# A change to a kernel

A Trainium2 kernel in Tile for eight cores. Each change is traced through the code before it is run; then its result is given, and at the end why.

## The inputs

From the reference program:

~~~python
kernel_name = 'mk_cond_seq_d1_seqx_r4_10689e'
~~~

The reference program's inputs, by name, type and shape, before any split over the cores:

~~~text
x: bfloat16 [128, 64, 256]
cond_1024: bfloat16 [128, 256]
L0_cond_norm1_g: bfloat16 [256]
L0_cond_norm1_b: bfloat16 [256]
L0_cond_Wq: bfloat16 [256, 256]
L0_cond_Wk: bfloat16 [256, 256]
L0_cond_Wv: bfloat16 [256, 256]
L0_cond_Wo: bfloat16 [256, 256]
L0_cond_norm2_g: bfloat16 [256]
L0_cond_norm2_b: bfloat16 [256]
L0_cond_W1: bfloat16 [256, 1024]
L0_cond_W2: bfloat16 [1024, 256]
L0_cond_ada_W: bfloat16 [256, 1536]
L0_cond_ada_b: bfloat16 [1536]
~~~

## The kernel

This version passes the check below. Parts that the changes do not touch are left out, as marked.

~~~python
import ml_dtypes
import numpy as np
import concourse.bass as bass
import concourse.tile as tile
from concourse import mybir
from concourse.libnrt import ArmIdentity
from concourse.replica_groups import get_dma_mask_from_physical
ACT = mybir.ActivationFunctionType
ALU = mybir.AluOpType
F32 = mybir.dt.float32
BF = mybir.dt.bfloat16
ET = mybir.EngineType
# ... lines 13 to 18 left out
def _tables():
    n = np.arange(64, dtype=np.float64)
    f = 1.0 / 10000.0 ** (np.arange(0, 16, 2, dtype=np.float64) / 16)
    cos = np.cos(np.outer(f, n))
    sin = np.sin(np.outer(f, n))
    cos16 = np.concatenate([cos, cos], 0)
    sin16 = np.repeat(sin, 2, axis=0)
    tq = np.concatenate([cos16, sin16], 0)
    rope = np.stack([np.tile(tq, (4, 1)), np.tile(cos16, (8, 1)), np.tile(sin16, (8, 1))], 1)
    rot = np.zeros((16, 16))
# ... lines 29 to 31 left out
    exp = np.zeros((128, 4, 128))
    for half in range(2):
        for r in range(4):
            s = slice(16 * (4 * half + r), 16 * (4 * half + r) + 16)
            top, bot = slice(32 * r, 32 * r + 16), slice(32 * r + 16, 32 * r + 32)
            exp[s, half, top] = np.eye(16)
            exp[s, half, bot] = rot
            exp[s, 2 + half, top] = rot.T
            exp[s, 2 + half, bot] = np.eye(16)
    ones = np.zeros((128, 2, 32))
    ones[:, 0, 0:16] = 1.0
    ones[:, 1, 16:32] = 1.0
    mats = np.concatenate([exp.reshape(128, 512), np.eye(128), ones.reshape(128, 64), rope.reshape(128, 192)], 1)
    return np.ascontiguousarray(mats.astype(np.float32)).astype(ml_dtypes.bfloat16)
LIFT = 20.0
def kernel(tc: tile.TileContext, ins: dict, outs: list) -> None:
# ... lines 48 to 50 left out
    of = out[:, :, :].rearrange("b n c -> (b n) c").rearrange("(r t p) c -> r p t c", p=128, r=8)
# ... lines 52 to 54 left out
    with ExitStack() as es:
        sb = es.enter_context(tc.sbuf_pool(name="sb", bufs=1))
        wk = es.enter_context(tc.sbuf_pool(name="wk", bufs=3))
        dr = es.enter_context(tc.tile_pool(name="dr", bufs=1, space=bass.MemoryType.DRAM))
        ps = es.enter_context(tc.psum_pool(name="ps", bufs=1))
        bufs = {"pj": 2, "S": 2, "pv": 2, "tp": 1, "yp": 1}
        def one(name, tag="pj", dt=F32):
            return ps.tile([128, 512 if dt == F32 else 1024], dt, name=name, tag=tag, bufs=bufs[tag])
        def wview(name):
            return W[name][:, :].rearrange("(k p) c -> p k c", p=128)
        x = [sb.tile([128, 2, 256], BF, name=f"x{s}") for s in range(4)]
        cond = sb.tile([16, 256], BF, name="cond")
        vecs = sb.tile([20, 128], BF, name="vecs")
        adab_r = sb.tile([1, 4, 256], BF, name="adab_r")
        gb2 = sb.tile([16, 2, 256], BF, name="gb2")
        adaw_m = sb.tile([128, 2, 512], BF, name="adaw_m")
        adaw_r = sb.tile([128, 2, 4, 256], BF, name="adaw_r")
        consts = sb.tile([128, 896], BF, name="consts_sb")
        wq = sb.tile([128, 2, 256], BF, name="wq")
        wk_ = sb.tile([128, 2, 256], BF, name="wk_")
        wv = sb.tile([128, 2, 256], BF, name="wv")
        wo = sb.tile([128, 2, 256], BF, name="wo")
        w1 = sb.tile([128, 2, 1024], BF, name="w1")
        w2 = sb.tile([128, 8, 256], BF, name="w2")
        adaw = wview("ada_W")
        adab = W["ada_b"][:].rearrange("(r c) -> r c", c=128)
        adab1 = W["ada_b"][:].rearrange("(r c) -> r c", r=1)
        nc.scalar.preload_act_table_set("natural_log_exp_and_others")
        nc.sync.dma_start(cond[:], ins["cond_1024"][:, :])
        nc.scalar.dma_start(consts[:, 512:640], consts_d[:, 512:640])
        nc.sync.dma_start(x[0][:], xf[:, 0:2, :])
        nc.sync.dma_start(adaw_m[:], adaw[:, :, 0:512])
        nc.scalar.dma_start(x[1][:], xf[:, 2:4, :])
        nc.scalar.dma_start(vecs[0:12, :], adab)
        for i, nm in enumerate(["norm1_g", "norm1_b"]):
            nc.gpsimd.dma_start(vecs[12 + 2 * i : 14 + 2 * i, :], W[nm][:].rearrange("(r c) -> r c", c=128))
        nc.sync.dma_start(wk_[:], wview("Wk"))
        nc.sync.dma_start(wq[:], wview("Wq"))
        nc.sync.dma_start(consts[:, 0:512], consts_d[:, 0:512])
        nc.sync.dma_start(consts[:, 640:896], consts_d[:, 640:896])
        nc.sync.dma_start(wv[:], wview("Wv"))
        nc.sync.dma_start(x[2][:], xf[:, 4:6, :])
        nc.sync.dma_start(x[3][:], xf[:, 6:8, :])
        for k in range(2):
            nc.sync.dma_start(adaw_r[:, k, 0, :], adaw[:, k, 512:768])
            nc.sync.dma_start(adaw_r[:, k, 1:4, :].rearrange("p a c -> p (a c)"), adaw[:, k, 768:1536])
        for i, nm in enumerate(["norm2_g", "norm2_b"]):
            nc.sync.dma_start(gb2[:, i, :], W[nm][:].rearrange("(r c) -> r c", r=1).broadcast_to([16, 256]))
        nc.sync.dma_start(adab_r[:, 0:1, :], adab1[:, 512:768].rearrange("r (a c) -> r a c", a=1))
        nc.sync.dma_start(adab_r[:, 1:4, :], adab1[:, 768:1536].rearrange("r (a c) -> r a c", a=3))
        nc.sync.dma_start(wo[:], wview("Wo"))
        nc.sync.dma_start(w1[:], wview("W1"))
        nc.sync.dma_start(w2[:], wview("W2"))
        expm = [consts[:, 128 * i : 128 * i + 128] for i in range(4)]
        ident = consts[:, 512:640]
        onesm = consts[:, 640:704].rearrange("p (e c) -> p e c", e=2)
        rope_t = consts[:, 704:896].rearrange("p (k n) -> p k n", k=3)
        wqd = sb.tile([128, 2, 16, 2, 16], BF, name="wqd")
        xnT = [sb.tile([128, 2, 512], BF, name=f"xnT{g}") for g in range(2)]
        qx = [sb.tile([128, 4, 512], BF, name=f"qx{g}") for g in range(2)]
        kx = [sb.tile([128, 4, 512], BF, name=f"kx{g}") for g in range(2)]
        kcs = [sb.tile([128, 2, 2, 512], BF, name=f"kcs{g}") for g in range(2)]
        vst = [sb.tile([128, 16, 32], BF, name=f"vst{t}") for t in range(8)]
        attnT = [sb.tile([128, 2, 256], BF, name=f"attnT{s}") for s in range(4)]
        x1 = [sb.tile([128, 2, 256], BF, name=f"x1{s}") for s in range(4)]
        xn2T = [sb.tile([128, 2, 256], BF, name=f"xn2T{s}") for s in range(4)]
        hT = [sb.tile([128, 8, 256], BF, name=f"hT{s}") for s in range(4)]
        ych = [sb.tile([128, 2, 256], BF, name=f"y{s}") for s in range(4)]
        gate = [sb.tile([128, 8, 256], BF, name=f"gate{i}") for i in range(4)]
        recv = [sb.tile([128, 7, 2, 256], BF, name=f"recv{s}") for s in range(4)]
        modA = sb.tile([128, 2, 16], F32, name="modA")
        modB = sb.tile([128, 2, 16], F32, name="modB")
        ones1 = sb.tile([1, 16], BF, name="ones1")
        mhalf = sb.tile([128, 2], F32, name="mhalf")
        lift = sb.tile([128, 1], F32, name="lift")
        epsc = sb.tile([128, 1], F32, name="epsc")
        mv2 = sb.tile([128, 8, 2], F32, name="mv2")
        nc.gpsimd.memset(epsc[:], 1e-5)
        nc.gpsimd.memset(lift[:], LIFT)
        nc.gpsimd.memset(ones1[:], 1.0)
        nc.gpsimd.memset(mhalf[:], -0.5)
        for t in range(8):
            nc.gpsimd.memset(vst[t][:], 0.0)
        sg = sb.tile([128, 32], F32, name="sg")
        siluT = sb.tile([128, 2, 16], BF, name="siluT")
# ... lines 140 to 145 stand in the diff
                nc.tensor.transpose(tp[:, 16 * k : 16 * k + 16], cond[:, 128 * k : 128 * k + 128], ident[0:16, 0:16])
            nc.scalar.activation(sg[:], tp[:, 0:32], ACT.Exp, scale=-1.0)
            nc.vector.tensor_scalar(sg[:], sg[:], 1.0, None, op0=ALU.add)
            nc.vector.reciprocal(sg[:], sg[:])
            nc.vector.tensor_tensor(siluT[:].rearrange("p k b -> p (k b)"), sg[:], tp[:, 0:32], op=ALU.mult)
        def vec():
            tp = one("tp_v", "yp", BF)
            nc.tensor.transpose(tp[:, 0:16], vecs[0:16, :], ident[0:16, 0:16])
            nc.scalar.copy(vecT[:, 0:16], tp[:, 0:16])
        def mod():
            mp = one("mod")
            mpv = mp[:, 0:64].rearrange("p (k b) -> p k b", k=4)
            for m in range(4):
                for k in range(2):
                    nc.tensor.matmul(mpv[:, m, :], adaw_m[:, k, 128 * m : 128 * m + 128], siluT[:, k, :], start=(k == 0), stop=(k == 1))
            bc = lambda c: vecT[:, c : c + 2, None].broadcast_to([128, 2, 16])
            nc.vector.tensor_tensor(mt[:], mpv, vecT[:, 0:4, None].broadcast_to([128, 4, 16]), op=ALU.add)
            nc.vector.scalar_tensor_tensor(modA[:], mt[:, 2:4], 1.0, bc(12), op0=ALU.add, op1=ALU.mult)
            nc.vector.scalar_tensor_tensor(tmpb[:], mt[:, 2:4], 1.0, bc(14), op0=ALU.add, op1=ALU.mult)
            nc.vector.tensor_tensor(modB[:], tmpb[:], mt[:, 0:2], op=ALU.add)
        def rows():
            gp = [one("gatep", "pv") for _ in range(2)]
            gv = [gp[a // 2][0:16, 256 * (a % 2) : 256 * (a % 2) + 256] for a in range(4)]
            for h in range(2):
# ... lines 170 to 182 stand in the diff
                src = gd[:, i, :].rearrange("(t b) c -> b t c", b=2)
                for b in range(2):
                    nc.sync.dma_start(gate[i][64 * b : 64 * b + 64], src[b : b + 1].broadcast_to([64, 8, 256]))
        xh1 = {}
        def stat1(s):
            st = wk.tile([128, 2, 6], F32, name="st1")
            mv = wk.tile([128, 2, 2], F32, name="mv1", bufs=4)
            rs = wk.tile([128, 2], F32, name="rs1", bufs=4)
            for i in range(2):
                nc.vector.bn_stats(st[:, i, :], x[s][:, i, :])
                nc.vector.bn_aggr(mv[:, i, :], st[:, i, :])
            xh1[s] = (mv, rs)
        def rstd1(s):
            mv, rs = xh1[s]
            nc.scalar.activation(rs[:], mv[:, :, 1], ACT.Ln, bias=epsc[:])
            nc.scalar.activation(rs[:], rs[:], ACT.Exp, scale=-0.5)
        def hat1(s):
            mv, rs = xh1[s]
            xh = wk.tile([128, 2, 256], BF, name="xh1")
            for i in range(2):
                nc.vector.tensor_scalar(xh[:, i, :], x[s][:, i, :], mv[:, i, 0:1], rs[:, i : i + 1], op0=ALU.subtract, op1=ALU.mult)
            xh1[s] = xh
        def htr1(s):
            xh = xh1[s]
            tpp = one("tp1", "yp" if s % 2 else "tp", BF)
            for k in range(2):
                for i in range(2):
                    o = 256 * k + 128 * i
                    nc.tensor.transpose(tpp[:, o : o + 128], xh[:, i, 128 * k : 128 * k + 128], ident)
            xh1[s] = tpp
        def modl1(s):
            tpp = xh1[s]
            g = s // 2
            nk = 1 if s == 0 else 2
            ks = slice(0, nk)
            tv = tpp[:, 0 : 256 * nk].rearrange("p (k b n) -> p k b n", k=nk, n=64)
            bco = lambda m: m[:, ks, 4 * s : 4 * s + 4, None].broadcast_to([128, nk, 4, 64])
            t1 = wk.tile([128, 2, 4, 64], BF, name="t1")
            dst = xnT[g][:, :, 256 * (s % 2) : 256 * (s % 2) + 256]
            nc.vector.tensor_tensor(t1[:, ks], tv, bco(modA), op=ALU.mult)
            nc.vector.tensor_tensor(dst[:, ks].rearrange("p k (b n) -> p k b n", n=64), t1[:, ks], bco(modB), op=ALU.add)
            if nk == 1:
                for b in range(4):
                    c = 4 * s + b
                    nc.scalar.activation(dst[:, 1, 64 * b : 64 * b + 64], tpp[:, 256 + 64 * b : 320 + 64 * b], ACT.Identity, scale=modA[:, 1, c : c + 1], bias=modB[:, 1, c : c + 1])
        def b64(ap):
# ... lines 229 to 264 stand in the diff
                for u in (-1, 0, 1):
                    for e in range(2):
                        for j in range(4):
                            h = 8 * mf + 2 * j + e
                            cols = slice(32 * j, 32 * j + 32)
                            for b in range(2):
# ... lines 271 to 323 stand in the diff
                for m in range(4):
                    rows = slice(32 * r, 32 * r + 32)
                    nc.tensor.matmul(Sv[:, m, :], qs[rows, m, :], ks[rows, m, :], start=True, stop=True, tile_position=(32 * r, 0))
                mx = wk.tile([128, 4], F32, name="mx", bufs=1)
                sm = wk.tile([128, 4, 64], F32, name="sm", bufs=1)
                for b in range(2):
                    hs = slice(64 * b, 64 * b + 64)
                    nc.vector.tensor_reduce(mx[hs], Sv[hs, :, hs], axis=mybir.AxisListType.X, op=ALU.max)
                    nc.vector.tensor_tensor(sm[hs], Sv[hs, :, hs], mx[hs, :, None].broadcast_to([64, 4, 64]), op=ALU.subtract)
                nc.scalar.activation(sm[:], sm[:], ACT.Exp, scale=0.25)
                nc.vector.tensor_reduce(mx[:], sm[:], axis=mybir.AxisListType.X, op=ALU.add)
                nc.vector.reciprocal(mx[:], mx[:])
                for b in range(2):
                    hs = slice(64 * b, 64 * b + 64)
                    nc.vector.tensor_tensor(pn[hs, r, :, hs], sm[hs], mx[hs, :, None].broadcast_to([64, 4, 64]), op=ALU.mult)
                tq = one("tq", "tp", BF)
                for m in range(4):
                    nc.tensor.transpose(tq[:, 128 * m : 128 * m + 128], pn[:, r, m, :], ident)
                nc.vector.tensor_copy(pt[:, r].rearrange("p m n -> p (m n)"), tq[:, 0:512])
            p = one("pv", "pv")
            for mf in range(2):
                for j in range(4):
                    for e in range(2):
# ... lines 347 to 359 stand in the diff
        def lnA(xi, mv):
            U = xi.shape[1]
            st = wk.tile([128, 2, 6], F32, name="st2")
            rs = wk.tile([128, 2], F32, name="rs2")
# ... lines 364 to 371 stand in the diff
            xh = wk.tile([128, 2, 256], BF, name="xh2")
            for i in range(U):
                nc.vector.tensor_scalar(xh[:, i, :], xi[:, i, :], mv[:, i, 0:1], rs[:, i : i + 1], op0=ALU.subtract, op1=ALU.mult)
            xm = wk.tile([128, 2, 256], BF, name="xm2")
            nc.vector.tensor_tensor(xm[:, 0:U], xh[:, 0:U], ga, op=ALU.mult)
# ... lines 377 to 392 stand in the diff
            for j in range(per):
# ... lines 394 to 425 stand in the diff
            p = one("warm", "S")
            for _ in range(n):
# ... lines 428 to 436 stand in the diff
                table[name](*[int(a) for a in args.split(",") if a])
        for d in range(2):
# ... lines 439 to 466 stand in the diff
                stages[f"g{i}"] = [128, 1, 256]
            outs_ = {"x1": [128, 1, 256], "xn": [128, 2, 128], "y": [128, 1, 256]}
            dm = {n: dr.tile([8] + sh, BF, name=f"d_{n}") for n, sh in stages.items()}
            om = {n: dr.tile([8] + sh, BF, name=f"d_{n}") for n, sh in outs_.items()}
            for c in range(8):
                s, u = c // 2, c % 2
                g, o = s // 2, 256 * (s % 2) + 128 * u
                src = {
                    "q": qx[g][:, :, o : o + 128],
                    "k": kx[g][:, :, o : o + 128],
                    "v": vst[c][:],
                    "x": x[s][:, u : u + 1, :],
                }
                for i in range(4):
                    src[f"g{i}"] = gate[i][:, c : c + 1, :]
                for n, ap in src.items():
                    nc.sync.dma_start(dm[n][c], ap)
            t = {n: sb.tile(sh, BF, name=f"s_{n}") for n, sh in stages.items()}
            to = {n: sb.tile(sh, BF, name=f"so_{n}") for n, sh in outs_.items()}
            at = sb.tile([128, 2, 128], BF, name="s_at")
            hs = sb.tile([128, 8, 128], BF, name="s_h")
            pn = sb.tile([128, 4, 4, 128], BF, name="s_pn")
            mvs = sb.tile([128, 1, 2], F32, name="s_mv")
            nc.gpsimd.memset(pn[:].rearrange("p r m n -> p (r m n)"), 0.0)
            with tc.For_i(0, 8) as c:
# ... lines 492 to 503 stand in the diff
                s, u = c // 2, c % 2
# ... lines 505 to 514 stand in the diff
        ids = [ArmIdentity(k, n=NARM) for k in range(NARM)]
        phys = {a.logical: a.pa for a in ids}
        with tc.collective(replica_groups=[list(range(8))], shared_outs=[r[:] for r in recv], sems=4) as cc:
            def ship(chunks):
                for arm in tc.SwitchCoreId([ET.Pool, ET.SP], n=NARM):
                    base = arm.logical - arm.logical % 8
                    me = arm.logical % 8
                    if me:
                        tgt = phys[base]
                        mask = get_dma_mask_from_physical(arm.pa.phys, tgt.phys)
                        for s in chunks:
                            cc.remote_dma(recv[s][:, me - 1], ych[s][:], remote_sem=cc.sems[s], pid=tgt.pnc, routing_id=tgt.rid, dma_engine_mask=mask)
                    else:
                        cc.wait_entry_barrier(synchronizes=[recv[s][:] for s in chunks])
                        n = sum(bin(get_dma_mask_from_physical(phys[base + r].phys, arm.pa.phys)).count("1") for r in range(1, 8))
                        for s in chunks:
                            cc.wait_inc(cc.sems[s], n, acquire=[recv[s][:]])
                        for s in chunks:
                            nc.sync.dma_start(of[0, :, 2 * s : 2 * s + 2, :], ych[s][:])
# ... lines 534 to 540 stand in the diff
~~~

## The check

Each version is built for the chip and then run in the instruction-level simulator with its race detector on. The run must end, and the outputs must be finite and agree with the reference within bounds. A version can fail by a data race, a semaphore race, a deadlock, NaN or inf, wrong values, a read of memory that it has not written, or a refusal by the build. The simulator fills memory that was never written with NaN and refuses most reads of bytes that still belong to an earlier tile. Tile gives a tile its slot at its first write; tiles of one tag take their slots in the order in which the code first writes them, while other ready work may be reordered; a deadlock over slots is found when the kernel is built.

## Change 1, to the kernel above

~~~diff
--- before.py
+++ after.py
@@ -140,6 +140,8 @@
         vecT = sb.tile([128, 20], F32, name="vecT")
         mt = sb.tile([128, 4, 16], F32, name="modT")
         tmpb = sb.tile([128, 2, 16], F32, name="modt")
+        T = {}
+        gs = sb.tile([16, 4, 256], BF, name="gs")
         def silu():
             tp = one("tp_c", "tp", BF)
             for k in range(2):
@@ -170,13 +172,18 @@
                 for k in range(2):
                     nc.tensor.matmul(gp[h][0:16, :], siluT[:, k, :], adaw_r[:, k, 2 * h : 2 * h + 2, :].rearrange("p a c -> p (a c)"), start=(k == 0), stop=False)
                 nc.tensor.matmul(gp[h][0:16, :], ones1[:], adab_r[:, 2 * h : 2 * h + 2, :].rearrange("p a c -> p (a c)"), start=False, stop=True)
-            gs = sb.tile([16, 4, 256], BF, name="gs")
+            T["rows"] = gv
+        def rowsA():
+            gv = T["rows"]
+            nc.scalar.mul(gs[:, 0, :], gv[0], float(np.exp(-LIFT)))
+            nc.scalar.copy(gs[:, 3, :], gv[3])
+        def rowsD():
+            gv = T["rows"]
             tb = sb.tile([16, 256], F32, name="tb")
-            nc.scalar.mul(gs[:, 0, :], gv[0], float(np.exp(-LIFT)))
             nc.vector.scalar_tensor_tensor(gs[:, 1, :], gv[2], 1.0, gb2[:, 0, :], op0=ALU.add, op1=ALU.mult)
             nc.vector.scalar_tensor_tensor(tb[:], gv[2], 1.0, gb2[:, 1, :], op0=ALU.add, op1=ALU.mult)
             nc.vector.tensor_tensor(gs[:, 2, :], tb[:], gv[1], op=ALU.add)
-            nc.scalar.copy(gs[:, 3, :], gv[3])
+        def rowsS():
             gd = dr.tile([16, 4, 256], BF, name="gd")
             nc.sync.dma_start(gd[:], gs[:])
             for i in range(4):
@@ -229,36 +236,49 @@
             return ap.rearrange("p (b n) -> p b n", n=64)
         def rt(k):
             return rope_t[:, k : k + 1, :].broadcast_to([128, 8, 64])
-        def kproj(g, m):
-            p = one("kp")
+        def kpP(g, m):
+            p = T["kp", g, m] = one("kp")
             for k in range(2):
                 nc.tensor.matmul(p[:], wk_[:, k, 128 * m : 128 * m + 128], xnT[g][:, k, :], start=(k == 0), stop=(k == 1))
+        def kpD(g, m):
             for c in range(2):
-                nc.vector.tensor_tensor(b64(kcs[g][:, m, c, :]), b64(p[:]), rt(1 + c), op=ALU.mult)
-        def qproj(g, m):
-            p = one("qp")
+                nc.vector.tensor_tensor(b64(kcs[g][:, m, c, :]), b64(T["kp", g, m][:]), rt(1 + c), op=ALU.mult)
+        def evac(key):
+            e = wk.tile([128, 512], BF, name="pe", bufs=4)
+            nc.scalar.copy(e[:], T[key][:])
+            T[key] = e
+        def kpA(g, m):
+            evac(("kp", g, m))
+        def qpA(g, m):
+            evac(("qp", g, m))
+        def qpP(g, m):
+            p = T["qp", g, m] = one("qp")
             for k in range(2):
                 lw = wqd[:, k, 4 * m : 4 * m + 4].rearrange("p h d c -> p (h d c)")
                 nc.tensor.matmul(p[:], lw, xnT[g][:, k, :], start=(k == 0), stop=(k == 1))
-            nc.vector.tensor_tensor(b64(qx[g][:, m, :]), b64(p[:]), rt(0), op=ALU.mult)
-        def kexp(g, m):
-            p = one("kxp", ("S", "pv")[m % 2] if g == 0 else "pj")
+        def qpD(g, m):
+            nc.vector.tensor_tensor(b64(qx[g][:, m, :]), b64(T["qp", g, m][:]), rt(0), op=ALU.mult)
+        def kxP(g, m):
+            p = T["kx", g, m] = one("kxp", ("S", "pv")[m % 2] if g == 0 else "pj")
             for c in range(2):
                 nc.tensor.matmul(p[:], expm[2 * c + m % 2], kcs[g][:, m // 2, c, :], start=(c == 0), stop=(c == 1))
-            nc.scalar.copy(kx[g][:, m, :], p[:])
-        def vproj(g, i):
-            p = one("vp")
+        def kxA(g, m):
+            nc.scalar.copy(kx[g][:, m, :], T["kx", g, m][:])
+        def vpP(g, i):
+            p = T["vp", g, i] = one("vp")
             for u in range(2):
                 o = 256 * i + 128 * u
                 for k in range(2):
                     nc.tensor.matmul(p[:, 256 * u : 256 * u + 256], xnT[g][:, k, o : o + 128], wv[:, k, :], start=(k == 0), stop=(k == 1))
+        def vpA(g, i):
+            p = T["vp", g, i]
             for u in range(2):
                 nc.scalar.copy(vst[4 * g + 2 * i + u][:, :, 0:16], p[:, 256 * u : 256 * u + 256].rearrange("p (h c) -> p h c", c=16))
         exps = []
         def vblock(v, h):
             f = v[:].rearrange("p h c -> p (h c)")
             return f[:, 32 * h - 16 * (h % 2) : 32 * h - 16 * (h % 2) + 32]
-        def pv_mm(vs, pt):
+        def pv_mm(vs, pt, o):
             res = [one("pv", "pv") for _ in range(2)]
             pvs = [p[:].rearrange("p (k m u n) -> p k m u n", k=2, m=2, u=2) for p in res]
             for mf in range(2):
@@ -271,53 +291,59 @@
                                 rows = slice(64 * b, 64 * b + 64)
                                 kw = dict(start=(e == 0), stop=(e == 1), skip_group_check=True, tile_position=(64 * b, 32 * j))
                                 if u < 0:
-                                    nc.tensor.matmul(pvs[b][cols, 1, mf], onesm[rows, e, :], pt[rows, h % 4, h // 4], **kw)
+                                    nc.tensor.matmul(pvs[b][cols, 1, mf], onesm[rows, e, :], pt[rows, h // 4, h % 4, o : o + 2], **kw)
                                 else:
-                                    nc.tensor.matmul(pvs[b][cols, 0, mf, u, :], vblock(vs[u], h)[rows], pt[rows, h % 4, h // 4, u, :], **kw)
+                                    nc.tensor.matmul(pvs[b][cols, 0, mf, u, :], vblock(vs[u], h)[rows], pt[rows, h // 4, h % 4, o + u, :], **kw)
             return res
         def av(t):
             return t[:].rearrange("p m (u b n) -> p b m u n", u=2, b=2)
         pts = {}
-        def score(s, rp):
-            g = s // 2
-            o = 256 * (s % 2)
-            if rp == 0:
-                pts[s] = wk.tile([128, 4, 4, 2, 64], BF, name="pt", bufs=2)
-            pt = pts[s]
-            if True:
-                Ss = [one("S", "S") for _ in range(2)]
-                for m in range(4):
-                    for u in range(2):
-                        for b in range(2):
-                            for rr in range(2):
-                                r = 2 * rp + rr
-                                c = o + 128 * u + 64 * b
-                                Sv = Ss[rr][:].rearrange("p (m u n) -> p m u n", m=4, u=2)
-                                nc.tensor.matmul(
-                                    Sv[64 * b : 64 * b + 64, m, u, :],
-                                    kx[g][32 * r : 32 * r + 32, m, c : c + 64],
-                                    qx[g][32 * r : 32 * r + 32, m, c : c + 64],
-                                    start=True,
-                                    stop=True,
-                                    skip_group_check=True,
-                                )
-                for rr in range(2):
-                    exps.append(nc.scalar.activation(pt[:, 2 * rp + rr].rearrange("p m u n -> p (m u n)"), Ss[rr][:], ACT.Exp, scale=0.25))
+        def SP(g, kind, rp):
+            Ss = T["S", g, kind, rp] = [one("S", "S") for _ in range(2)]
+            ms, us = (range(2 * kind, 2 * kind + 2), range(4)) if kind < 2 else (range(4), range(2 * kind - 4, 2 * kind - 2))
+            for i, m in enumerate(ms):
+                for j, u in enumerate(us):
+                    for b in range(2):
+                        for rr in range(2):
+                            r, c = 2 * rp + rr, 128 * u + 64 * b
+                            rows, f = slice(32 * r, 32 * r + 32), 64 * (len(us) * i + j)
+                            nc.tensor.matmul(
+                                Ss[rr][64 * b : 64 * b + 64, f : f + 64],
+                                kx[g][rows, m, c : c + 64],
+                                qx[g][rows, m, c : c + 64],
+                                start=True,
+                                stop=True,
+                                skip_group_check=True,
+                            )
+        def SA(g, kind, rp):
+            if g not in pts:
+                pts[g] = wk.tile([128, 4, 4, 4, 64], BF, name="ptg", bufs=2)
+            for rr in range(2):
+                r = 2 * rp + rr
+                if kind < 2:
+                    dst = pts[g][:, 2 * kind : 2 * kind + 2, r]
+                else:
+                    dst = pts[g][:, :, r, 2 * kind - 4 : 2 * kind - 2]
+                src = T["S", g, kind, rp][rr][:].rearrange("p (m u n) -> p m u n", m=dst.shape[1], n=64)
+                exps.append(nc.scalar.activation(dst.rearrange("p m u n -> p m (u n)"), src.rearrange("p m u n -> p m (u n)"), ACT.Exp, scale=0.25))
         zs = {}
-        def valP(s):
+        def vPP(s):
+            T["pv", s] = pv_mm(vst[2 * s : 2 * s + 2], pts[s // 2], 2 * (s % 2))
+        def vPA(s):
             zs[s] = []
-            for b, p in enumerate(pv_mm(vst[2 * s : 2 * s + 2], pts[s])):
+            for p in T["pv", s]:
                 rz = wk.tile([128, 256], F32, name="rz", bufs=4)
                 nc.scalar.activation(rz[:], p[:, 256:512], ACT.Ln)
+                zs[s].append((p, rz))
+            for p, rz in zs[s]:
                 exps.append(nc.scalar.activation(rz[:], rz[:], ACT.Exp, scale=-1.0, bias=lift[:]))
-                zs[s].append((p, rz))
-        def valD(s):
+        def vD(s):
             for b, (p, rz) in enumerate(zs[s]):
                 nc.vector.tensor_tensor(av(attnT[s])[:, b], b4(p[:, 0:256]), b4(rz[:]), op=ALU.mult)
         def b4(ap):
             return ap.rearrange("p (m u n) -> p m u n", m=2, u=2)
         def attn_safe(qs, ks, vs, pn, dst):
-            pt = wk.tile([128, 4, 4, 128], BF, name="pt", bufs=2)
+            pt = wk.tile([128, 4, 4, 4, 64], BF, name="ptg", bufs=2)[:, 0:2].rearrange("p a r u n -> p (a r u n)").rearrange("p (r m n) -> p r m n", r=4, m=4)
             for r in range(4):
                 S = one("S", "S")
                 Sv = S[:].rearrange("p (m n) -> p m n", m=4)
@@ -347,13 +373,15 @@
                         h = 8 * mf + 2 * j + e
                         nc.tensor.matmul(p[32 * j : 32 * j + 32, 128 * mf : 128 * mf + 128], vblock(vs, h), pt[:, h % 4, h // 4, :], start=(e == 0), stop=(e == 1), skip_group_check=True, tile_position=(0, 32 * j))
             nc.vector.tensor_scalar(dst[:].rearrange("p m n -> p (m n)"), p[:, 0:256], float(np.exp(LIFT)), None, op0=ALU.mult)
-        def wo_res(at, g0, xin, xo, eng):
-            U = xo.shape[1]
+        def wo_mm(at, U):
             p = one("yp", "yp")
             pv = p[:, 0 : 256 * U].rearrange("p (u c) -> p u c", u=U)
             for u in range(U):
                 for k in range(2):
                     nc.tensor.matmul(pv[:, u, :], at[:, k, 128 * u : 128 * u + 128], wo[:, k, :], start=(k == 0), stop=(k == 1))
+            return pv
+        def wo_add(pv, g0, xin, xo, eng):
+            U = xo.shape[1]
             tmp = wk.tile([128, 2, 256], BF, name="yt")
             nc.vector.tensor_tensor(tmp[:, 0:U], pv, g0, op=ALU.mult)
             eng.tensor_tensor(xo[:], tmp[:, 0:U], xin[:], op=ALU.add)
@@ -364,8 +392,7 @@
             for i in range(U):
                 nc.vector.bn_stats(st[:, i, :], xi[:, i, :])
                 nc.vector.bn_aggr(mv[:, i, :], st[:, i, :])
-            nc.gpsimd.tensor_scalar(rs[:, 0:U], mv[:, :, 1], 1e-5, None, op0=ALU.add)
-            nc.gpsimd.tensor_tensor(rs[:, 0:U], rs[:, 0:U], mhalf[:, 0:U], op=ALU.pow)
+            nc.gpsimd.tensor_scalar(rs[:, 0:U], mv[:, :, 1], 1e-5, -0.5, op0=ALU.add, op1=ALU.pow)
             return rs
         def lnD(xi, mv, rs, ga, gb):
             U = xi.shape[1]
@@ -377,16 +404,18 @@
             xo = wk.tile([128, 2, 256], BF, name="xo2")
             nc.vector.tensor_tensor(xo[:, 0:U], xm[:, 0:U], gb, op=ALU.add)
             return xo
-        def lnP(xo, dst):
-            U = dst.shape[2] // 128
+        def lnP(xo, U):
             tpp = one("tp2", "tp", BF)
             for k in range(2):
                 for i in range(U):
                     o = 128 * (U * k + i)
                     nc.tensor.transpose(tpp[:, o : o + 128], xo[:, i, 128 * k : 128 * k + 128], ident)
+            return tpp
+        def lnT(tpp, dst):
+            U = dst.shape[2] // 128
             nc.scalar.copy(dst[:].rearrange("p k n -> p (k n)"), tpp[:, 0 : 256 * U])
         gelus = []
-        def up(xn, h, jp):
+        def up(xn, jp):
             w = xn.shape[2]
             per = 512 // w
             hp = one("hp", "pv" if jp % 2 else "S")
@@ -394,32 +423,60 @@
                 for k in range(2):
                     c = 128 * (per * jp + j)
                     nc.tensor.matmul(hp[:, w * j : w * j + w], w1[:, k, c : c + 128], xn[:, k, :], start=(k == 0), stop=(k == 1))
+            return hp
+        def act(hp, h, jp):
+            per = 512 // h.shape[2]
             gelus.append(nc.scalar.activation(h[:, per * jp : per * jp + per, :].rearrange("p j n -> p (j n)"), hp[:], ACT.Gelu))
-        def down(xr, h, g3, dst):
-            U = dst.shape[1]
+        def down(h, U):
             p = one("op")
             pv = p[:, 0 : 256 * U].rearrange("p (u c) -> p u c", u=U)
             for u in range(U):
                 for j in range(8):
                     nc.tensor.matmul(pv[:, u, :], h[:, j, 128 * u : 128 * u + 128], w2[:, j, :], start=(j == 0), stop=(j == 7))
+            return pv
+        def fin(pv, xr, g3, dst):
+            U = dst.shape[1]
             tmp = wk.tile([128, 2, 256], BF, name="ot")
             nc.vector.tensor_tensor(tmp[:, 0:U], pv, g3, op=ALU.mult)
             nc.vector.tensor_tensor(dst[:], tmp[:, 0:U], xr[:], op=ALU.add)
         def gt(i, s):
             return gate[i][:, 2 * s : 2 * s + 2, :]
-        def back(s):
-            wo_res(attnT[s], gt(0, s), x[s], x1[s], nc.vector if s == 3 else nc.gpsimd)
+        def woP(s):
+            T["wo", s] = wo_mm(attnT[s], 2)
+        def woD(s):
+            wo_add(T["wo", s], gt(0, s), x[s], x1[s], nc.vector)
         ln = {}
-        def l2A(s):
+        def lA(s):
             ln[s] = lnA(x1[s], mv2[:, 2 * s : 2 * s + 2, :])
-        def l2D(s):
+        def lD(s):
             ln[s] = lnD(x1[s], mv2[:, 2 * s : 2 * s + 2, :], ln[s], gt(1, s), gt(2, s))
-        def l2P(s):
-            lnP(ln[s], xn2T[s])
-        def hid(s, jp):
-            up(xn2T[s], hT[s], jp)
-        def ffn2(s):
-            down(x1[s], hT[s], gt(3, s), ych[s])
+        def lP(s):
+            T["ln", s] = lnP(ln[s], 2)
+        def lT(s):
+            lnT(T["ln", s], xn2T[s])
+        def hP(s, jp):
+            T["h", s, jp] = up(xn2T[s], jp)
+        def hA(s, jp):
+            act(T["h", s, jp], hT[s], jp)
+        def fP(s):
+            T["f", s] = down(hT[s], 2)
+        def fD(s):
+            fin(T["f", s], x1[s], gt(3, s), ych[s])
+        zz = sb.tile([128, 8], BF, name="zz")
+        onec = sb.tile([128, 1], BF, name="onec")
+        fl = sb.tile([1, 8], F32, name="fl")
+        fs = sb.tile([1, 1], F32, name="fs")
+        fi = sb.tile([1, 1], mybir.dt.int32, name="fi")
+        nc.gpsimd.memset(onec[:], 1.0)
+        def gZ():
+            nc.vector.tensor_scalar(zz[:], mv2[:, :, 1], 0.0, None, op0=ALU.mult)
+        def gP():
+            p = T["flag"] = one("flag", "yp")
+            nc.tensor.matmul(p[0:1, 0:8], onec[:], zz[:], start=True, stop=True)
+        def gD():
+            nc.vector.tensor_scalar(fl[:], T["flag"][0:1, 0:8], 1.0, None, op0=ALU.is_lt)
+            nc.vector.tensor_reduce(fs[:], fl[:], axis=mybir.AxisListType.X, op=ALU.add)
+            nc.vector.tensor_copy(fi[:], fs[:])
         warm_in = sb.tile([128, 512], BF, name="warm_in")
         nc.vector.memset(warm_in[:], 0.5)
         def warm(n):
@@ -428,9 +485,11 @@
                 nc.tensor.matmul(p[:], warm_in[:, 0:128], warm_in[:], start=True, stop=True)
         def run(seq):
             table = {
-                "st": stat1, "rs": rstd1, "hx": hat1, "ht": htr1, "mo": modl1, "kp": kproj, "qp": qproj, "kx": kexp, "vp": vproj,
-                "S": score, "vP": valP, "vD": valD, "wo": back, "lA": l2A, "lD": l2D, "lP": l2P, "h": hid, "f": ffn2,
-                "silu": silu, "w": warm, "vec": vec, "mod": mod, "rows": rows,
+                "st": stat1, "rs": rstd1, "hx": hat1, "ht": htr1, "mo": modl1, "silu": silu, "w": warm, "vec": vec, "mod": mod,
+                "rows": rows, "rowsA": rowsA, "rowsD": rowsD, "rowsS": rowsS, "gZ": gZ, "gP": gP, "gD": gD,
+                "kpP": kpP, "kpA": kpA, "kpD": kpD, "qpP": qpP, "qpA": qpA, "qpD": qpD, "kxP": kxP, "kxA": kxA, "vpP": vpP, "vpA": vpA,
+                "SP": SP, "SA": SA, "vPP": vPP, "vPA": vPA, "vD": vD, "woP": woP, "woD": woD,
+                "lA": lA, "lD": lD, "lP": lP, "lT": lT, "hP": hP, "hA": hA, "fP": fP, "fD": fD,
             }
             for item in seq.split():
                 name, _, args = item.partition(":")
@@ -439,28 +498,17 @@
             nc.gpsimd.tensor_copy(wqd[:, :, :, d, :], wq[:].rearrange("p k (h c) -> p k h c", c=16))
         with tc.manual_schedule(engines={ET.PE, ET.Activation, ET.DVE}):
             run(
-                "w:4 st:0 silu rs:0 w:4 vec hx:0 ht:0 st:1 rs:1 mod mo:0 w:5 hx:1 st:2 ht:1 w:4 mo:1 rs:2 "
-                "kp:0,0 kp:0,1 qp:0,0 kx:0,0 kx:0,1 qp:0,1 kx:0,2 kx:0,3 qp:0,2 qp:0,3 "
-                "S:0,0 st:3 rs:3 hx:2 hx:3 vp:0,0 vp:0,1 ht:2 ht:3 S:0,1 mo:2 mo:3 rows "
-                "kp:1,0 kp:1,1 S:1,0 vP:0 qp:1,0 kx:1,0 S:1,1 qp:1,1 kx:1,1 vD:0 qp:1,2 kx:1,2 vP:1 qp:1,3 kx:1,3 vp:1,0 wo:0 vp:1,1 "
-                "S:2,0 vD:1 wo:1 S:2,1 lA:0 S:3,0 vP:2 lA:1 lD:0 S:3,1 vD:2 vP:3 lP:0 wo:2 lD:1 lP:1 vD:3 "
-                "h:0,0 h:0,2 wo:3 h:0,1 h:0,3 lA:2 lD:2 lA:3 lP:2 h:1,0 h:1,1 f:0 lD:3 h:1,2 lP:3 h:1,3 "
+                "w:4 st:0 silu rs:0 w:4 vec hx:0 ht:0 st:1 rs:1 mod mo:0 w:5 hx:1 ht:1 w:4 mo:1 kpP:0,0 kpD:0,0 qpP:0,0 kpP:0,1 qpA:0,0 "
+                "qpD:0,0 kxP:0,0 kxA:0,0 kxP:0,1 kxA:0,1 qpP:0,1 qpA:0,1 qpD:0,1 SP:0,0,0 SA:0,0,0 SP:0,0,1 SA:0,0,1 kpA:0,1 kpD:0,1 "
+                "qpP:0,2 qpP:0,3 qpA:0,2 qpD:0,2 qpA:0,3 qpD:0,3 kxP:0,2 kxA:0,2 kxP:0,3 kxA:0,3 SP:0,1,0 SA:0,1,0 SP:0,1,1 SA:0,1,1 "
+                "vpP:0,0 vpA:0,0 vpP:0,1 vpA:0,1 vPP:0 vPA:0 vD:0 rows rowsA rowsD rowsS vPP:1 vPA:1 vD:1 st:2 rs:2 hx:2 ht:2 mo:2 st:3 "
+                "rs:3 hx:3 ht:3 mo:3 kpP:1,0 kpD:1,0 qpP:1,0 qpD:1,0 kxP:1,0 kxA:1,0 kxP:1,1 kxA:1,1 qpP:1,1 qpD:1,1 kpP:1,1 kpD:1,1 "
+                "qpP:1,2 qpD:1,2 qpP:1,3 qpD:1,3 kxP:1,2 kxA:1,2 kxP:1,3 kxA:1,3 SP:1,2,0 SA:1,2,0 SP:1,2,1 SA:1,2,1 SP:1,3,0 SA:1,3,0 "
+                "SP:1,3,1 SA:1,3,1 vpP:1,0 vpA:1,0 vpP:1,1 vpA:1,1 woP:0 woD:0 lA:0 lD:0 lP:0 lT:0 vPP:2 vPA:2 vD:2 vPP:3 vPA:3 vD:3 "
+                "woP:1 woD:1 lA:1 lD:1 lP:1 lT:1 woP:2 woD:2 lA:2 lD:2 lP:2 lT:2 woP:3 woD:3 lA:3 gZ lD:3 lP:3 lT:3 gP gD hP:0,0 hA:0,0 "
+                "hP:0,1 hA:0,1 hP:0,2 hA:0,2 hP:0,3 hA:0,3 fP:0 fD:0 hP:1,0 hA:1,0 hP:1,1 hA:1,1 hP:1,2 hA:1,2 hP:1,3 hA:1,3 fP:1 fD:1 "
             )
         nosync = mybir.DependencyInfo(mybir.DependencyClass.NoSync, mybir.DependencyReason.DATA)
-        def guard():
-            zz = sb.tile([128, 8], BF, name="zz")
-            onec = sb.tile([128, 1], BF, name="onec")
-            nc.gpsimd.memset(onec[:], 1.0)
-            nc.vector.tensor_scalar(zz[:], mv2[:, :, 1], 0.0, None, op0=ALU.mult)
-            p = one("flag", "yp")
-            nc.tensor.matmul(p[0:1, 0:8], onec[:], zz[:], start=True, stop=True)
-            fl = sb.tile([1, 8], F32, name="fl")
-            fs = sb.tile([1, 1], F32, name="fs")
-            fi = sb.tile([1, 1], mybir.dt.int32, name="fi")
-            nc.vector.tensor_scalar(fl[:], p[0:1, 0:8], 1.0, None, op0=ALU.is_lt)
-            nc.vector.tensor_reduce(fs[:], fl[:], axis=mybir.AxisListType.X, op=ALU.add)
-            nc.vector.tensor_copy(fi[:], fs[:])
-            return nc.values_load(fi[:], min_val=0, max_val=8)
         def recompute():
             stages = {"q": [128, 4, 128], "k": [128, 4, 128], "v": [128, 16, 32], "x": [128, 1, 256]}
             for i in range(4):
@@ -492,12 +540,12 @@
                 for n in stages:
                     nc.sync.dma_start(t[n][:], dm[n][bass.ds(c, 1)].rearrange("o p a c -> (o p) a c"))
                 attn_safe(t["q"], t["k"], t["v"], pn, at)
-                wo_res(at, t["g0"][:], t["x"], to["x1"], nc.vector)
+                wo_add(wo_mm(at, 1), t["g0"][:], t["x"], to["x1"], nc.vector)
                 rs = lnA(to["x1"], mvs)
-                lnP(lnD(to["x1"], mvs, rs, t["g1"][:], t["g2"][:]), to["xn"])
+                lnT(lnP(lnD(to["x1"], mvs, rs, t["g1"][:], t["g2"][:]), 1), to["xn"])
                 for jp in range(2):
-                    up(to["xn"], hs, jp)
-                down(to["x1"], hs, t["g3"][:], to["y"])
+                    act(up(to["xn"], jp), hs, jp)
+                fin(down(hs, 1), to["x1"], t["g3"][:], to["y"])
                 for n, d in om.items():
                     nc.sync.dma_start(d[bass.ds(c, 1)].rearrange("o p a c -> (o p) a c"), to[n][:])
             for c in range(8):
@@ -505,10 +553,8 @@
                 nc.sync.dma_start(x1[s][:, u : u + 1, :], om["x1"][c])
                 nc.sync.dma_start(xn2T[s][:, :, 128 * u : 128 * u + 128], om["xn"][c])
                 nc.sync.dma_start(ych[s][:, u : u + 1, :], om["y"][c])
-        fine = guard()
-        run("f:1")
-        n_exps = len(exps)
-        for e in exps[:n_exps]:
+        fine = nc.values_load(fi[:], min_val=0, max_val=8)
+        for e in exps:
             tc.add_manual_dep(gelus[0].ins, e.ins.name, nosync, reason="one table switch")
         with tc.If(fine < 8):
             recompute()
@@ -534,7 +580,11 @@
                             for u in range(2):
                                 nc.sync.dma_start(of[1:8, :, 2 * s + u, :].rearrange("r p c -> p r c"), recv[s][:, :, u, :])
             ship([0, 1])
-            run("h:2,0 h:2,1 h:2,2 h:2,3 h:3,0 h:3,1 f:2")
+            run(
+                "hP:2,0 hA:2,0 hP:2,1 hA:2,1 hP:2,2 hA:2,2 hP:2,3 hA:2,3 hP:3,0 hA:3,0 hP:3,1 hA:3,1 fP:2 fD:2 "
+            )
             ship([2])
-            run("h:3,2 h:3,3 f:3")
+            run(
+                "hP:3,2 hA:3,2 hP:3,3 hA:3,3 fP:3 fD:3 "
+            )
             ship([3])
~~~

### Trace

1. The hunks in diff order.
 - `T = {}` is new, and `gs` moves to an earlier call.
 - `rows` splits into `rows`, `rowsA`, `rowsD` and `rowsS` (tag "pv").
 - Projections split into P/A/D parts; `evac` adds an SBUF copy "pe" with 4 slots.
 - `score` becomes `SP`/`SA` over a 512-column group, and `pt` becomes "ptg" `[128, 4, 4, 4, 64]`.
 - `valP` splits, and `attn_safe` borrows "ptg".
 - `wo_res`, `lnP`, `up` and `down` split into matmul and evacuation.
 - `lnA` fuses add and pow on GpSimd.
 - `guard` becomes `gZ`/`gP`/`gD` inside the manual schedule.
 - The sequence strings and the `exps` loop change.

2. `rows`: `T["rows"] = gv` holds views of two "pv" tiles. `rowsA` reads gv[0] and gv[3]; `rowsD` reads gv[2] and gv[1]; together they fill gs rows 0 to 3. The order is `rows rowsA rowsD rowsS`, so all four rows are written before `nc.sync.dma_start(gd[:], gs[:])`. ACT and DVE both read each bank, but Tile's dependencies serialize engine pairs in one bank. The next "pv" user is `vPP:1`, after both readers.

3. "pj" has two slots; does the reordered start lock? The allocations, in order, are mod, kp00, qp00, kp01, qp01, qp02, qp03. qp00 needs `mod`'s DVE read, which precedes it. For kp01, `kpD:0,0`, issued before it, frees a slot. For qp01, `qpA:0,0`, issued before it, leaves one free. For qp02, `qpA:0,1` has freed the slot of qp01. qp03 needs `kpA:0,1`, which stands three items ahead of `qpP:0,3`. No release stands behind its waiter. For g=1, `kxP` also uses "pj", and each tile is followed by its reader at once.

4. "S" and "pv": `kxP:0,0` takes S and `kxP:0,1` takes pv, each read at once by `kxA`. `SP:0,0,0` takes both S slots, and `SA:0,0,0` precedes `SP:0,0,1`. `kxA:0,3` releases pv before `vPP:0`. `vPP:1` follows `vD:0` and the rows readers. "tp" and "yp" have one slot: `ht:2`/`mo:2`, `ht:3`/`mo:3`, then `woP`/`woD` pairs, then `gP`/`gD` on "yp". `lP`/`lT` alternate on "tp". No cycle appears.

5. `evac` replaces the dictionary entry, so `qpD:0,0` reads `e`, not PSUM; `qpA:0,0` precedes it. `kpA:0,1` precedes `kpD:0,1`. The ones without an A part read PSUM directly. There are four "pe" uses before g=1 (qp00, qp01, kp01, qp02) and a fifth, qp03, whose slot needs `qpD:0,0`, long past. The extra bf16 rounding of q and k is near 2^-9, on values rounded to bf16 immediately afterwards anyway.

6. Coverage before score reads: `SP:0,0,*` uses m = 0, 1 and columns 0 to 511. `kx[0]` m 0, 1 come from `kxA:0,0` and `kxA:0,1`, which need kcs half 0 from `kpD:0,0`. `qx[0]` m 0, 1 come from `qpD:0,0` and `qpD:0,1`. `mo:0` and `mo:1` filled both 256-column halves of `xnT[0]`. `SP:0,1,*` follows `kxA:0,3` and `qpD:0,3`. In g=1, `SP:1,2,0` takes all four m and u = 0, 1 after `kxA:1,3`. All are written first.

7. Index arithmetic. Kind 0: ms = 0, 1, us = 0..3, so f = 64·(4i+j), last 448. Kind 3: us = 2, 3, f = 64·(2i+j), last 448, and c = 128·3+64 = 448, so the last slice ends at 512. `SA` writes `pts[g][:, 0:2, r]`, shape [128,2,4,64], or `[:, :, r, 2:4]`, shape [128,4,2,64]; u and n are adjacent, so `(u n)` merges, and src is viewed with the same m. `pv_mm` reads `pt[rows, h // 4, h % 4, o + u, :]`; h = 4m + r matches the write, and o = 2·(s%2) picks the right pair. For the ones product, `o : o + 2` gives 128 columns.

8. Do row tiles collide in a bank? The Trainium skill's PSUM page says two TensorE row tiles may not share a bank at once. In `SP`, bank `Ss[rr]` receives only r = 2·rp + rr, one row group, with b giving different column halves. In `pv_mm`, b selects both the row tile and `pvs[b]`. Each quadrant's first_mm pair e = 0, 1 finishes before the next start there, since the u loop is outside e. No collision and no lost partial sum.

9. `vPA`: two Ln, then two Exp, with rz from four slots; `vPA:2` reuses slots released by `vD:0`. `vPP:0` needs vst[0:2] from `vpA:0,0`; `vPP:3` needs vst[6:8] from `vpA:1,1`. Both precede.

10. Space grows: ptg 2×8192 replaces 2×4096, and pe adds 4096. In bytes with 32-byte padding:
 - inputs and weights 28160;
 - wqd to kcs 30720, reaching 58880;
 - vst 8192, attnT, x1 and xn2T 12288, hT 16384, ych 4096, gate 16384, recv 28672, reaching 144896;
 - small tiles to tmpb 1120, gs and tb 3072, warm_in 1024, flag tiles 160, reaching 150272;
 - recompute tiles 13856, reaching 164128.
 In wk: seven 3×1024 tags 21504, pe 4096, ptg 16384, rz 4096, sm and mx 1056, statistics 736, sum 47872. The total is 212000. The skill's SBUF page gives about 208 KiB usable, about 212,800 bytes. It fits by about 800 bytes, a thin margin.

11. `attn_safe` takes `[:, 0:2]` of ptg: 2·4·4·64 = 2048 elements, reshaped to 4×4×128. The slice is contiguous, so the merge is legal, and both earlier ptg users had ended by `vPP:3`.

12. `lnA`: `op0=ALU.add, op1=ALU.pow` on GpSimd, SBUF to SBUF, gives (var+1e-5)^-0.5, the same value as the former pair. `mhalf` is only left unread.

13. Guard: `gZ` follows `lA:3`, so all eight `mv2` columns are written; `onec` is set earlier. A NaN still fails is_lt, `fi` falls below 8, and `values_load` comes after `gD`. The gelu edge: `hA:0,0` stands behind every SA and vPA item, so the added edges agree with ACT order.

14. Helper shapes: `act` uses per = 512//h.shape[2], 2 for hT and 4 for s_h, matching `up`. `hP:2,*` and `hP:3,*` run after the If, so they read the recomputed `xn2T`; `fP:1 fD:1` ended before it, and the If overwrites `ych` as intended. hT[3] is full after `hA:3,3`, before `fP:3`.

15. Weighing: no fault met. The riskiest points are the SBUF margin of about 800 bytes, closed by the sum in step 10, and the kp01 slot held across several items, closed by `kpA:0,1` standing before `qpP:0,3`. The forecast is a pass; a build refusal over space is the leading alternative.

Verdict before the run: it passes the check (chance of passing: 80 in 100).

### Result

The version was refused by the build.

~~~text
AssertionError: tensor_scalar on nc.gpsimd: op0=add and op1=pow must each be one of bypass, add, subtract, mult, max, min, is_equal, is_gt, is_ge, is_le, is_lt, the Pool engine's TENSOR_SCALAR op set (neuron-cc: NCC_IXCG966 "Instruction engine check failed (Pool)"; a bit-vector op pair is a Vector-engine-only form there, NCC_IBIR766). not_equal and the bit-vector ops run on nc.vector.tensor_scalar; divide, pow, mod and abs_max on neither engine's tensor_scalar
~~~

## Trying a fix

The message refuses a `tensor_scalar` on `nc.gpsimd` with op0=add and op1=pow: add is in the Pool engine's listed op set, pow is not, and the text adds that pow is on neither engine's `tensor_scalar`. The printed line with that pair is in `lnA`, where the change fused `1e-5, -0.5, op0=ALU.add, op1=ALU.pow`. Before it, a `tensor_scalar` did only the add, and a `tensor_tensor` with `mhalf`, filled with -0.5, did the pow; that form built. Step 12 judged the values equal and did not ask whether the instruction exists. The repair has to take pow out of `tensor_scalar`, so moving the fused line to `nc.vector` would not do. Splitting it at this place serves both callers, `lA` and `recompute`, and uses the `mhalf` tile that is still there. No other printed `tensor_scalar` takes pow.

~~~diff
--- before.py
+++ after.py
@@ -393,5 +393,6 @@
                 nc.vector.bn_stats(st[:, i, :], xi[:, i, :])
                 nc.vector.bn_aggr(mv[:, i, :], st[:, i, :])
-            nc.gpsimd.tensor_scalar(rs[:, 0:U], mv[:, :, 1], 1e-5, -0.5, op0=ALU.add, op1=ALU.pow)
+            nc.gpsimd.tensor_scalar(rs[:, 0:U], mv[:, :, 1], 1e-5, None, op0=ALU.add)
+            nc.gpsimd.tensor_tensor(rs[:, 0:U], rs[:, 0:U], mhalf[:, 0:U], op=ALU.pow)
             return rs
         def lnD(xi, mv, rs, ga, gb):
~~~

The two instructions are those of the passing kernel, with the same operands, and `mhalf` is two columns wide for U of 1 or 2. No tile is added, so the patch leaves the SBUF total of step 10 alone. The refusal came while `lnA` was being traced, so slot allocation, the margin of about 800 bytes and the reordered sequence are still untested and may hide a second fault. The orders recounted in steps 3 to 9 speak for a pass. Chance of passing: 82 in 100.

The patched version passed the check.

The run confirms the cause and that the rest of change 1 builds and passes; the patched version was not run on a chip. The patch cures the fault for the check and gives up only the fusion in `lnA`, one more GpSimd instruction per call. Another place to mend is the Ln and Exp pair that `rstd1` uses on ScalarE, untried in `lnA`. The margin of about 800 bytes is a sum from the trace, which a pass does not prove.

## Why change 1 failed

The build's own message supplies the rule: each op of a `tensor_scalar` is judged against the set of that instruction on that engine, so one refused op condemns the pair. Before the change the lines were protected because the power was a `tensor_tensor` whose exponent came from a tile. Slots, banks and schedule play no part.

On a chip. The build refuses this version, so no program exists and nothing reaches a chip.

The trace in hindsight. Step 12 went wrong. It quoted "`op0=ALU.add, op1=ALU.pow` on GpSimd, SBUF to SBUF" and checked only the memory and the arithmetic; that the instruction accepts the pair was assumed. The removed lines were a cue: they spent the tile `mhalf` on a constant exponent, which a scalar operand would have made needless if the form were accepted. The cue does not prove the rule, which the message states.

Step 15 therefore named the margin of about 800 bytes and the kp01 slot as the riskiest points, and a build refusal over space as the leading alternative to a pass. The refusal was over an operand form, and with that cured the patched version passed, so neither of those two points was a fault for the check.

Step 5 also misplaces a count. All five "pe" uses (`qpA:0,0`, `qpA:0,1`, `kpA:0,1`, `qpA:0,2`, `qpA:0,3`) belong to g=0, and none follows in the g=1 part. Its conclusion about the fifth slot stands.

To carry over. When a change puts a new op into a `tensor_scalar`, fused or alone, check each of `op0` and `op1` against the set that this instruction accepts on its engine; `pow` accepted in `tensor_tensor` says nothing of `tensor_scalar`.
